# A change to a kernel

A Trainium2 kernel in Tile. Each change is traced through the code before it is run; then its result is given, and at the end why.

## The inputs

From the reference program:

~~~python
kernel_name = 'mk_gnn_preln_d4_gnn_r16_1abbb4'
~~~

The reference program's inputs, by name, type and shape:

~~~text
x: float32 [3125, 128]
src: int32 [100000]
dst: int32 [100000]
edge_attr_64: float32 [100000, 64]
edge_weight: float32 [100000]
L0_gnn_W: float32 [3, 128, 128]
L0_gnn_a_src: float32 [3, 128]
L0_gnn_a_dst: float32 [3, 128]
L0_gnn_b: float32 [3, 128]
L1_gnn_mW1: float32 [320, 128]
L1_gnn_mb1: float32 [128]
L1_gnn_mW2: float32 [128, 128]
L1_gnn_mb2: float32 [128]
L1_gnn_mW3: float32 [128, 128]
L1_gnn_mb3: float32 [128]
L1_gnn_uW1: float32 [256, 128]
L1_gnn_ub1: float32 [128]
L1_gnn_uW2: float32 [128, 128]
L1_gnn_ub2: float32 [128]
L1_gnn_gamma: float32 [128]
L1_gnn_beta: float32 [128]
L2_gnn_Wl0: float32 [128, 128]
L2_gnn_bl0: float32 [128]
L2_gnn_Wr0: float32 [128, 128]
L2_gnn_br0: float32 [128]
L2_gnn_att0: float32 [4, 32]
L2_gnn_bias0: float32 [128]
L2_gnn_g0: float32 [128]
L2_gnn_b0: float32 [128]
L2_gnn_Wl1: float32 [128, 128]
L2_gnn_bl1: float32 [128]
L2_gnn_Wr1: float32 [128, 128]
L2_gnn_br1: float32 [128]
L2_gnn_att1: float32 [4, 32]
L2_gnn_bias1: float32 [128]
L2_gnn_g1: float32 [128]
L2_gnn_b1: float32 [128]
L3_gnn_W1: float32 [128, 128]
L3_gnn_b1: float32 [128]
L3_gnn_g1: float32 [128]
L3_gnn_be1: float32 [128]
L3_gnn_W2: float32 [128, 128]
L3_gnn_b2: float32 [128]
L3_gnn_g2: float32 [128]
L3_gnn_be2: float32 [128]
~~~

## The kernel

This version passes the check below. Parts that the changes do not touch are left out, as marked.

~~~python
import math
from contextlib import ExitStack, contextmanager
import concourse.bass as bass
import concourse.tile as tile
from concourse import mybir
from concourse._compat import with_exitstack
F32 = mybir.dt.float32
BF16 = mybir.dt.bfloat16
I32 = mybir.dt.int32
AF = mybir.ActivationFunctionType
ALU = mybir.AluOpType
AX = mybir.AxisListType
# ... lines 13 to 15 left out
P = 128
C = 4
SL = C * P
# ... lines 19 to 23 left out
def general_path(ctx: ExitStack, tc: tile.TileContext, a: dict, out: bass.AP):
    nc = tc.nc
    N, D = a["x"].shape
    E, DE = a["edge_attr_64"].shape
    assert D == P and DE == RW - 4
    NT = -(-N // P)
    NL = N - (NT - 1) * P
    NP = NT * P
    EP = next(p for p in range(P - 1, 0, -1) if E % p == 0)
    J = E // EP
# ... lines 34 to 36 left out
    HEADS, HD = a["L2_gnn_att0"].shape
    LAYERS = a["L0_gnn_W"].shape[0]
    AW = D + HEADS
    const = ctx.enter_context(tc.tile_pool(name="const", bufs=1))
    node = ctx.enter_context(tc.tile_pool(name="node", bufs=1))
    dram = ctx.enter_context(tc.tile_pool(name="dram", bufs=1, space=DRAM))
    def bc(ap, shape):
        return ap.to_broadcast(shape)
    iota_row = const.tile([P, P], F32, name="iota_row")
    nc.gpsimd.iota(iota_row, pattern=[[1, P]], base=0, channel_multiplier=0,
                   allow_small_or_imprecise_dtypes=True)
    pidx = const.tile([P, 1], F32, name="pidx")
    nc.gpsimd.iota(pidx, pattern=[[0, 1]], base=0, channel_multiplier=1,
                   allow_small_or_imprecise_dtypes=True)
    ident = const.tile([P, P], F32, name="ident")
    nc.vector.tensor_scalar(ident, iota_row, pidx, None, ALU.is_equal)
    ident_bf = const.tile([P, P], BF16, name="ident_bf")
    nc.vector.tensor_copy(ident_bf, ident)
    ones = const.tile([P, P], F32, name="ones")
    nc.vector.memset(ones, 1.0)
    live = const.tile([P, 1], F32, name="live")
    nc.vector.tensor_scalar(live, pidx, float(NL), None, ALU.is_lt)
    def load_matrix(name, src):
        t = const.tile([src.shape[0], src.shape[1]], F32, name=name)
        nc.sync.dma_start(t, src)
        return t
    def load_column(name, src, n=P):
        t = const.tile([n, 1], F32, name=name)
        nc.sync.dma_start(t, bass.AP(tensor=src.tensor, offset=src.offset, ap=[[1, n], [1, 1]]))
        return t
    def load_row(name, src, n=P):
        t = const.tile([P, n], F32, name=name)
# ... lines 69 to 76 left out
    src_i = const.tile([P, NCH], I32, name="src_i")
    dst_l = const.tile([P, NCH], F32, name="dst_l")
    dst_bf = const.tile([P, NCH], BF16, name="dst_bf")
    wgt = const.tile([P, NCH], F32, name="wgt")
    tile_i = const.tile([1, G], I32, name="tile_i")
    rec = dram.tile([P * NCH, RW], F32, name="rec")
    with tc.tile_pool(name="sort", bufs=1) as sort, \
            tc.tile_pool(name="sort2", bufs=3) as sort2, \
            tc.tile_pool(name="sort_ps", bufs=1, space=PSUM) as sort_ps:
# ... lines 86 to 100 left out
        before = sort.tile([P, P], F32, name="before")
# ... lines 102 to 109 left out
        for t in range(NT):
            mask = sort2.tile([EP, J], F32, name="mask")
            nc.vector.tensor_scalar(mask, dtile, float(t), None, ALU.is_equal)
# ... lines 113 to 140 left out
        for t in range(NT):
            mask = sort2.tile([EP, J], F32, name="mask")
            nc.vector.tensor_scalar(mask, dtile, float(t), None, ALU.is_equal)
# ... lines 144 to 152 left out
        row = sort.tile([EP, J], I32, name="row")
        nc.vector.scalar_tensor_tensor(row, lane, float(NCH), slot_i, ALU.mult, ALU.add)
        ea = a["edge_attr_64"].rearrange("(p j) f -> p j f", p=EP)
        for j0 in range(0, J, JB):
            js = slice(j0, j0 + JB)
# ... lines 158 to 160 left out
            nc.scalar.copy(r[:, :, 4:RW], attr)
# ... lines 162 to 165 left out
            for j in range(JB):
                st = nc.gpsimd.indirect_dma_start(
                    out=rec, out_offset=bass.IndirectOffsetOnAxis(ap=row[:, j0 + j:j0 + j + 1], axis=0),
# ... lines 169 to 181 left out
    wp = ctx.enter_context(tc.tile_pool(name="wp", bufs=2))
    ps = ctx.enter_context(tc.tile_pool(name="ps", bufs=2, space=PSUM))
# ... lines 184 to 202 left out
    def normalized(Y, out_t):
# ... lines 204 to 207 left out
        nc.vector.tensor_sub(out_t, Y, bc(st[:, 0, :, None], [P, NT, D]))
        nc.vector.tensor_mul(sq, out_t, out_t)
# ... lines 210 to 213 left out
        nc.vector.tensor_mul(out_t, out_t, bc(st[:, 1, :, None], [P, NT, D]))
# ... lines 215 to 249 left out
        pt = ps.tile([P, SL], F32, name="bank")
# ... lines 251 to 256 left out
        pt = destination_rows(s)
# ... lines 258 to 262 left out
    def slot_by_node(s, weight):
        w = wp.tile([P, C, P], F32, name="w")
        for c in range(C):
            k = s * C + c
            if weight is None:
                nc.vector.tensor_scalar(w[:, c, :], iota_row, dst_l[:, k:k + 1], None, ALU.is_equal)
            else:
                nc.vector.tensor_scalar(w[:, c, :], iota_row, dst_l[:, k:k + 1], weight(c, k),
                                        ALU.is_equal, ALU.mult)
# ... lines 272 to 281 left out
    def segment_max(m, far, column):
        rows = ps.tile([P, SL], F32, name="rows")
        for c in range(C):
            nc.tensor.transpose(rows[:, c * P:(c + 1) * P], bc(column(c), [P, P]), ident)
        junk = wp.tile([P, SL], F32, name="junk")
        nc.vector.tensor_tensor_reduce(junk, far, rows, 1.0, -BIG, ALU.add, ALU.max, m)
# ... lines 288 to 370 left out
    def message_layer(H, deg):
# ... lines 372 to 396 left out
        for s in range(G):
# ... lines 398 to 401 left out
            nc.vector.tensor_scalar(at, destination_rows(s), pidx, None, ALU.is_equal)
# ... lines 403 to 405 left out
            et = ps.tile([DE, SL], F32, name="rows")
# ... lines 407 to 409 left out
            nc.scalar.copy(ets, et)
# ... lines 411 to 454 left out
    def dynamic_attention_layer(H, i):
# ... lines 456 to 465 left out
        att_h = const.tile([P, HEADS], F32, name=f"att_h{i}")
# ... lines 467 to 595 left out
F16 = mybir.dt.float16
U8 = mybir.dt.uint8
SP = mybir.EngineType.SP
NW = 16
FAR = 4096.0
SPREAD = 60.0
ER = 16
class Plan:
    def __init__(self, N, E, NT):
# ... lines 605 to 608 left out
        nw = -(-N // NW)
        self.nw = nw
        per = P // NW
        self.cw = []
        self.batches = []
        col = 0
        edges = [0, 1, 5, 13, NT]
        for b0, b1 in zip(edges, edges[1:]):
            c0, w0 = col, b0 * per
            for t in range(b0, b1):
                ws = range(t * per, min((t + 1) * per, nw))
                ks = [room(w * NW, (w + 1) * NW) for w in ws]
                if t > 0:
                    ks = [max(ks)] * len(ks)
                for w, k in zip(ws, ks):
                    self.cw.append((w, col, k))
                    col += k + k % 2
            self.batches.append((w0, min(b1 * per, nw), c0, col - c0))
        self.ccols = col
        self.ew = []
        col = 0
        for t in range(NT):
            cut = [0, 16, 48, 80, P] if t == 0 else [0, 64, P] if t < 3 else [0, P]
            for lo, hi in zip(cut, cut[1:]):
                lo, hi = t * P + lo, min(t * P + hi, nw * NW)
                k = room(lo, hi)
                self.ew.append((lo, hi, t, col, k))
                col += k
        self.ecols = col
@with_exitstack
def sorted_path(ctx: ExitStack, tc: tile.TileContext, a: dict, out: bass.AP, flag_out: bass.AP):
    nc = tc.nc
    N, D = a["x"].shape
    E, DE = a["edge_attr_64"].shape
    NT = -(-N // P)
    NL = N - (NT - 1) * P
    NP = NT * P
    EP = next(p for p in range(P - 3, 0, -1) if E % p == 0)
    J = E // EP
    HEADS, HD = a["L2_gnn_att0"].shape
    LAYERS = a["L0_gnn_W"].shape[0]
    HW = HD + 1
    AW = HEADS * HW
    plan = Plan(N, E, NT)
    NB = 2 * P
    KT = plan.ecols
    NE = len(plan.ew)
    const = ctx.enter_context(tc.tile_pool(name="f_const", bufs=1))
    dram = ctx.enter_context(tc.tile_pool(name="f_dram", bufs=1, space=DRAM))
    pools = []
    sm = ctx.enter_context(tc.tile_pool(name="f_sm", bufs=2))
    def bc(ap, shape):
        return ap.to_broadcast(shape)
    def bank(name):
        pool, bufs = pools[-1]
        return pool.tile([P, SL], F32, name=name, bufs=bufs.get(name, 2))
    @contextmanager
    def banks(name, **bufs):
        with tc.tile_pool(name=name, bufs=1, space=PSUM) as p:
            pools.append((p, bufs))
            yield
            pools.pop()
    iota_row = const.tile([P, P], F32, name="iota_row")
    nc.gpsimd.iota(iota_row, pattern=[[1, P]], base=0, channel_multiplier=0,
                   allow_small_or_imprecise_dtypes=True)
    pidx = const.tile([P, 1], F32, name="pidx")
    nc.gpsimd.iota(pidx, pattern=[[0, 1]], base=0, channel_multiplier=1,
                   allow_small_or_imprecise_dtypes=True)
    ident = const.tile([P, P], F32, name="ident")
    nc.vector.tensor_scalar(ident, iota_row, pidx, None, ALU.is_equal)
    ident_bf = const.tile([P, P], BF16, name="ident_bf")
    nc.vector.tensor_copy(ident_bf, ident)
    ones = const.tile([P, P], F32, name="ones")
    nc.vector.memset(ones, 1.0)
    ones_bf = const.tile([P, P], BF16, name="ones_bf")
    nc.vector.memset(ones_bf, 1.0)
    flags = const.tile([1, 8], F32, name="flags")
    nc.vector.memset(flags, 0.0)
    iota_key = const.tile([P, NT * NW], F16, name="iota_key")
    nc.gpsimd.iota(iota_key, pattern=[[1, NT * NW]], base=0, channel_multiplier=0,
# ... lines 689 to 694 stand in the diff
        nc.sync.dma_start(t, src)
        return t
    def load_column(name, src, n=P):
        t = weights[-1].tile([n, 1], F32, name=name)
        nc.sync.dma_start(t, bass.AP(tensor=src.tensor, offset=src.offset, ap=[[1, n], [1, 1]]))
        return t
    def load_row(name, src, n=P, parts=P):
        t = weights[-1].tile([parts, n], F32, name=name)
        nc.sync.dma_start(t, bass.AP(tensor=src.tensor, offset=src.offset, ap=[[0, parts], [1, n]]))
        return t
    def load_nodes(T):
        nc.vector.memset(T[:, NT - 1, :], 0.0)
        nc.scalar.dma_start(T[:, :NT - 1, :],
                            a["x"][:(NT - 1) * P, :].rearrange("(t p) f -> p t f", p=P))
        nc.scalar.dma_start(T[:NL, NT - 1, :], a["x"][(NT - 1) * P:, :])
    reads = []
    def at_register(row, i, span):
        (ld,), (r,) = nc.values_load_multi_w_load_instructions(
            row[0:1, i:i + 1], engines=[SP], min_val=0, max_val=E - span)
        if len(reads) >= 4:
            tc.add_manual_dep(ld.ins, reads[-4].ins.name,
                              mybir.DependencyInfo(mybir.DependencyClass.NoSync,
                                                   mybir.DependencyReason.DATA),
                              reason="registers are few")
        return r
    def transposed(Y, YT, name="D"):
        for t0 in range(0, NT, C):
            n = min(C, NT - t0)
            pt = bank(name)
            for i in range(n):
                nc.tensor.transpose(pt[:, i * P:(i + 1) * P], Y[:, t0 + i, :], ident)
            nc.vector.tensor_copy(YT[:, t0 * P:(t0 + n) * P], pt[:, :n * P])
        return YT
    def product(YT, W, use, name="D", n_max=C):
        width = W.shape[-1]
        for t0 in range(0, NT, n_max):
            n = min(n_max, NT - t0)
            pt = bank(name)[:, :n * width].rearrange("p (t f) -> p t f", f=width)
            for i in range(n):
                nc.tensor.matmul(pt[:, i, :], YT[:, (t0 + i) * P:(t0 + i + 1) * P], W,
                                 start=True, stop=True)
            use(t0, n, pt)
    def normalized(Y, out_t, sq):
        st = sm.tile([P, 2, NT], F32, name="ln_st")
        nc.vector.tensor_reduce(st[:, 0, :], Y, AX.X, ALU.add)
        nc.vector.tensor_scalar(st[:, 0, :], st[:, 0, :], 1.0 / D, None, ALU.mult)
        nc.vector.tensor_sub(out_t, Y, bc(st[:, 0, :, None], [P, NT, D]))
        nc.scalar.activation(sq, out_t, AF.Square)
        nc.vector.tensor_reduce(st[:, 1, :], sq, AX.X, ALU.add)
        nc.vector.tensor_scalar(st[:, 1, :], st[:, 1, :], 1.0 / D, EPS, ALU.mult, ALU.add)
        nc.scalar.activation(st[:, 1, :], st[:, 1, :], AF.Sqrt)
        nc.vector.reciprocal(st[:, 1, :], st[:, 1, :])
        nc.vector.tensor_mul(out_t, out_t, bc(st[:, 1, :, None], [P, NT, D]))
    def relu(Y):
        nc.vector.tensor_scalar(Y, Y, 0.0, None, ALU.max)
    ew_pool = ctx.enter_context(tc.tile_pool(name="f_ew", bufs=1))
    until_heads = ctx.enter_context(ExitStack())
    ew1_pool = until_heads.enter_context(tc.tile_pool(name="f_ew1", bufs=1, side="right"))
    base_c = ew_pool.tile([1, plan.nw], I32, name="base_c")
    base_e = ew_pool.tile([1, NE], I32, name="base_e")
    codes = dram.tile([E, 2], I32, name="codes")
    adj = dram.tile([NT, P, P // NW, NT * NW], F32, name="adj")
    kept = dram.tile([P, 3, plan.ccols], F32, name="kept")
    first_banks = ctx.enter_context(ExitStack())
    first_banks.enter_context(banks("f_ps0"))
    with tc.tile_pool(name="f_prep", bufs=1) as pp:
        dst_raw = pp.tile([EP, J], I32, name="dst_raw")
        nc.sync.dma_start(dst_raw, a["dst"].rearrange("(p j) -> p j", p=EP))
        src_raw = pp.tile([EP, J], I32, name="src_raw")
        nc.sync.dma_start(src_raw, a["src"].rearrange("(p j) -> p j", p=EP))
        ends_i = pp.tile([1, 2, EP], I32, name="ends_i")
        d = a["dst"]
        for i, at in enumerate((0, J - 1)):
            nc.scalar.dma_start(ends_i[:, i, :], bass.AP(tensor=d.tensor, offset=d.offset + at,
                                                         ap=[[0, 1], [J, EP]]))
        ends_f = pp.tile([1, 2, EP], F32, name="ends_f")
        nc.vector.tensor_copy(ends_f, ends_i)
        pt = bank("A")
        nc.tensor.matmul(pt[:, :EP], ones[0:1, :], ends_f[:, 0, :], start=True, stop=True)
        first = pp.tile([P, EP], F32, name="first")
        nc.vector.tensor_copy(first, pt[:, :EP])
        bound = pp.tile([P, 2], F32, name="bound")
        nc.gpsimd.iota(bound, pattern=[[NW * P, 2]], base=0, channel_multiplier=NW,
# ... lines 778 to 781 left out
        rows = a["dst"].rearrange("(b j) -> b j", j=J)
# ... lines 783 to 788 left out
        for i in range(2):
            found = pp.tile([P, J], I32, name=f"found{i}")
            nc.gpsimd.indirect_dma_start(
                out=found, out_offset=None, in_=rows,
# ... lines 793 to 812 left out
        for i, (lo, hi, _, _, k) in enumerate(plan.ew):
            lw, hw = lo // NW, hi // NW
            nc.gpsimd.tensor_scalar(ebase[:, i:i + 1], base[:, lw:lw + 1], float(E - k * P), None,
                                    ALU.min)
            nc.vector.tensor_scalar(over[:, plan.nw + i:plan.nw + i + 1], base[:, hw:hw + 1],
                                    base[:, lw:lw + 1], float(k * P), ALU.subtract, ALU.subtract)
        nc.vector.tensor_copy(base_e, ebase)
        nc.vector.tensor_reduce(flags[:, 0:1], over, AX.X, ALU.max)
        dst_f = pp.tile([EP, J], F32, name="dst_f")
        nc.vector.tensor_copy(dst_f, dst_raw)
        step = pp.tile([EP, J], F32, name="step")
        nc.vector.tensor_sub(step[:, :J - 1], dst_f[:, :J - 1], dst_f[:, 1:])
        back = pp.tile([EP, 1], F32, name="back")
        nc.vector.tensor_reduce(back, step[:, :J - 1], AX.X, ALU.max)
        nc.vector.tensor_scalar(back, back, 0.0, None, ALU.max)
        pt = bank("A")
        nc.tensor.matmul(pt[:1, :1], back, ones[:EP, 0:1], start=True, stop=True)
        nc.vector.tensor_copy(flags[:, 1:2], pt[:1, :1])
        nc.vector.tensor_sub(step[0:1, :EP - 1], ends_f[:, 1, :EP - 1], ends_f[:, 0, 1:])
        nc.vector.tensor_reduce(flags[:, 2:3], step[0:1, :EP - 1], AX.X, ALU.max)
        code = pp.tile([EP, J, 2], I32, name="code")
        wgt_raw = pp.tile([EP, J], F32, name="wgt_raw")
        nc.sync.dma_start(wgt_raw, a["edge_weight"].rearrange("(p j) -> p j", p=EP))
        nc.scalar.copy(code[:, :, 1].bitcast(F32), wgt_raw)
        nc.vector.scalar_tensor_tensor(code[:, :, 0], dst_f, 4096.0, src_raw, ALU.mult, ALU.add)
        nc.sync.dma_start(codes.rearrange("(p j) i -> p j i", p=EP), code)
    src_i = ew_pool.tile([P, KT], I32, name="src_i")
    one_wgt = ew1_pool.tile([P, KT, 2], F32, name="one_wgt")
    nc.vector.memset(one_wgt, 1.0)
    dst_l = ew_pool.tile([P, KT], F32, name="dst_l")
    dst_w = ew1_pool.tile([P, KT], F32, name="dst_w")
    def window_of(src, r, k):
        return src[bass.ds(r, P * k)].rearrange("(p k) -> p k", p=P)
    def load_edge_windows(pool):
        raw = pool.tile([P, KT], I32, name="raw", bufs=1)
        wraw = pool.tile([P, KT], F32, name="wraw", bufs=1)
        lo_r = pool.tile([P, KT], F32, name="lo_r", bufs=1)
        hi_r = pool.tile([P, KT], F32, name="hi_r", bufs=1)
        t_r = pool.tile([P, KT], F32, name="t_r", bufs=1)
        for i, (lo, hi, t, c0, k) in enumerate(plan.ew):
            cs = slice(c0, c0 + k)
            r = at_register(base_e, i, P * k)
            nc.sync.dma_start(src_i[:, cs], window_of(a["src"], r, k))
            nc.sync.dma_start(wraw[:, cs], window_of(a["edge_weight"], r, k))
            reads.append(nc.sync.dma_start(raw[:, cs], window_of(a["dst"], r, k)))
            nc.gpsimd.memset(lo_r[:, cs], float(lo))
            nc.gpsimd.memset(hi_r[:, cs], float(hi))
            nc.gpsimd.memset(t_r[:, cs], float(t * P))
        nc.vector.tensor_copy(one_wgt[:, :, 1], wraw)
        nc.vector.tensor_copy(dst_w, raw)
        nc.vector.tensor_tensor(lo_r, dst_w, lo_r, ALU.is_lt)
        nc.vector.tensor_tensor(hi_r, dst_w, hi_r, ALU.is_ge)
        nc.vector.tensor_add(lo_r, lo_r, hi_r)
        nc.vector.tensor_sub(dst_l, dst_w, t_r)
        nc.vector.scalar_tensor_tensor(dst_l, lo_r, FAR, dst_l, ALU.mult, ALU.add)
    def attention_layers(Z_out):
        with tc.tile_pool(name="f_cnt", bufs=1) as cp:
            count = cp.tile([P, NT, NP], U8, name="count")
            Z = cp.tile([P, NT, D], F32, name="Z")
            T = cp.tile([P, NT, D + 1], F32, name="T")
            load_nodes(Z)
            normalized(Z, Z, T[:, :, :D])
            relu(Z)
            ZT = cp.tile([P, NP], F32, name="ZT")
            transposed(Z, ZT)
            count_edges(count)
            load_nodes(Z_out)
            with tc.tile_pool(name="f_att", bufs=1) as ap:
                weights.append(ap)
                for l in range(LAYERS):
                    attention_layer(ap, l, count, Z, ZT, T)
            for t0 in range(0, NT, C):
                n = min(C, NT - t0)
                pt = bank("D")
                for i in range(n):
                    nc.tensor.transpose(pt[:, i * P:(i + 1) * P],
                                        ZT[:, (t0 + i) * P:(t0 + i + 1) * P], ident)
                nc.vector.tensor_add(Z_out[:, t0:t0 + n, :], Z_out[:, t0:t0 + n, :],
                                     pt[:, :n * P].rearrange("p (t f) -> p t f", f=D))
    n_key = NT * NW
# ... lines 893 to 899 stand in the diff
            nc.vector.memset(count[:, :, tail0:], 0)
            many = wp.tile([P, plan.nw], F32, name="many", bufs=1)
            below_255 = wp.tile([P, 1], F32, name="below_255", bufs=1)
            nc.vector.memset(below_255, -254.0)
            for w0, w1, c0, cols in plan.batches:
                code = wp.tile([P, cols, 2], I32, name="code", bufs=1)
                own = wp.tile([P, cols], F32, name="own", bufs=1)
                for w, col, k in plan.cw[w0:w1]:
                    r = at_register(base_c, w, P * k)
                    reads.append(nc.sync.dma_start(
                        code[:, col - c0:col - c0 + k, :],
                        codes[bass.ds(r, P * k), :].rearrange("(p k) i -> p k i", p=P)))
                    nc.gpsimd.memset(own[:, col - c0:col - c0 + k + k % 2], float(w))
                    if k % 2:
                        nc.gpsimd.memset(code[:, col - c0 + k:col - c0 + k + 1, :], 0)
                ti = wp.tile([P, cols], I32, name="ti", bufs=1)
                tf = wp.tile([P, cols], F32, name="tf", bufs=1)
                keep = wp.tile([P, 3, cols], F32, name="keep", bufs=2)
                key = keep[:, 0, :]
                low = wp.tile([P, cols], BF16, name="low", bufs=2)
                code_i = code[:, :, 0]
                nc.vector.tensor_scalar(ti, code_i, 16, None, ALU.logical_shift_right)
                nc.vector.tensor_tensor(own, ti, own, ALU.not_equal)
# ... lines 923 to 928 stand in the diff
                nc.vector.scalar_tensor_tensor(key, ti, float(NW), tf, ALU.mult, ALU.add)
                nc.scalar.copy(keep[:, 2, :], code[:, :, 1].bitcast(F32))
                nc.sync.dma_start(kept[:, :, c0:c0 + cols], keep)
                for w, col, k in plan.cw[w0:w1]:
                    pt = bank("ABC"[w % 3])
                    for k0 in range(0, k, 8):
                        kn = min(8, k - k0)
# ... lines 936 to 947 stand in the diff
                    nc.scalar.activation(junk, pt[:, :n_key], AF.Relu, bias=below_255,
                                         accum_out=many[:, w:w + 1])
            worst = wp.tile([P, 1], F32, name="worst", bufs=1)
            nc.vector.tensor_reduce(worst, many, AX.X, ALU.add)
            pt = bank("D")
            nc.tensor.matmul(pt[:1, :1], worst, ones[:, 0:1], start=True, stop=True)
            nc.vector.tensor_copy(flags[:, 3:4], pt[:1, :1])
            load_edge_windows(wp)
            for t in range(NT):
                own_t = count[:, t, t * P:(t + 1) * P]
                nc.vector.tensor_add(own_t, own_t, ident)
    def attention_layer(cp, l, count, Z, ZT, T):
        Wx = cp.tile([P, D + 1], F32, name="Wx")
        nc.scalar.dma_start(Wx[:, :D], a["L0_gnn_W"][l])
        bias = load_column("l0_b", a["L0_gnn_b"][l])
        wd = cp.tile([P, 1], F32, name="wd")
        for key, col in (("L0_gnn_a_src", Wx[:, D:D + 1]), ("L0_gnn_a_dst", wd)):
            v = load_row(key, a[key][l])
            nc.vector.tensor_mul(v, v, Wx[:, :D])
            nc.vector.tensor_reduce(col, v, AX.X, ALU.add)
        wd_b = cp.tile([P, P], F32, name="wd_b")
        nc.vector.tensor_copy(wd_b, bc(wd, [P, P]))
        s_src = cp.tile([P, NT], F32, name="s_src")
        def keep(t0, n, pt):
            nc.vector.tensor_copy(T[:, t0:t0 + n, :], pt)
        product(ZT, Wx, keep, n_max=3)
        nc.vector.tensor_copy(s_src, T[:, :, D])
        ext = cp.tile([P, 2], F32, name="ext")
        nc.vector.tensor_reduce(ext[:, 0:1], s_src, AX.X, ALU.max)
        nc.vector.tensor_reduce(ext[:, 1:2], s_src, AX.X, ALU.min)
        pt = bank("D")
        nc.tensor.transpose(pt[:1, :P], ext[:, 0:1], ident)
        nc.tensor.transpose(pt[:1, P:2 * P], ext[:, 1:2], ident)
        top = cp.tile([1, 2], F32, name="top")
        nc.vector.tensor_reduce(top[:, 0:1], pt[:1, :P], AX.X, ALU.max)
        nc.vector.tensor_reduce(top[:, 1:2], pt[:1, P:2 * P], AX.X, ALU.min)
        nc.vector.tensor_scalar(flags[:, 4 + l:5 + l], top[:, 0:1], top[:, 1:2], SPREAD,
                                ALU.subtract, ALU.subtract)
        pt = bank("D")
        nc.tensor.matmul(pt[:, 0:1], ones[0:1, :], top[:, 0:1], start=True, stop=True)
        most = cp.tile([P, 2], F32, name="most")
        nc.vector.tensor_copy(most[:, 0:1], pt[:, 0:1])
        nc.vector.tensor_scalar(most[:, 1:2], pt[:, 0:1], -SLOPE, None, ALU.mult)
        u = cp.tile([P, NT], F32, name="u")
        nc.scalar.activation(u, s_src, AF.Exp, bias=most[:, 1:2], scale=SLOPE)
        nc.vector.tensor_mul(T[:, :, :D], T[:, :, :D], bc(u[:, :, None], [P, NT, D]))
        nc.vector.tensor_copy(T[:, :, D], u)
        parts = [(0, 9), (9, 17), (17, NT)]
        for t0, t1 in parts:
            n = (t1 - t0) * P
            db = cp.tile([P, 9 * P], F32, name="db", bufs=2)
            for n0 in range(0, n, SL):
                n1 = min(n, n0 + SL)
                pt = bank("D")[:, :n1 - n0]
                nc.tensor.matmul(pt, wd_b, ZT[:, t0 * P + n0:t0 * P + n1], start=True, stop=True)
                nc.scalar.copy(db[:, n0:n1], pt)
            live = min(n, N - t0 * P)
            far = cp.tile([P, 2], F32, name="far", bufs=2)
            nc.vector.tensor_reduce(far[:, 0:1], db[:, :live], AX.X, ALU.max)
            nc.vector.tensor_reduce(far[:, 1:2], db[:, :live], AX.X, ALU.min)
            guard = cp.tile([P, 2], F32, name="guard", bufs=2)
            nc.vector.tensor_scalar(guard[:, 0:1], far[:, 0:1], most[:, 0:1], 0.0, ALU.add, ALU.max)
            nc.vector.tensor_scalar(guard[:, 1:2], guard[:, 0:1], SLOPE - 1.0, None, ALU.mult)
            spread = cp.tile([1, 2], F32, name="spread", bufs=2)
            nc.vector.tensor_scalar(spread[:, 0:1], far[0:1, 0:1], far[0:1, 1:2], top[:, 0:1],
                                    ALU.subtract, ALU.add)
            nc.vector.tensor_scalar(spread[:, 1:2], spread[:, 0:1], top[:, 1:2], SPREAD,
                                    ALU.subtract, ALU.subtract)
            nc.vector.tensor_max(flags[:, 4 + l:5 + l], flags[:, 4 + l:5 + l], spread[:, 1:2])
            accs = [bank(x) for x in "ABC"[:-(-(t1 - t0) // 3)]]
            for st in range(NT):
                p = cp.tile([P, 9 * P], F32, name="p", bufs=4)
                if st % 2:
                    nc.scalar.activation(p[:, :n], db[:, :n], AF.Relu, bias=s_src[:, st:st + 1])
                else:
                    nc.vector.tensor_scalar(p[:, :n], db[:, :n], s_src[:, st:st + 1], 0.0, ALU.add, ALU.max)
                nc.scalar.activation(p[:, :n], p[:, :n], AF.Exp, bias=guard[:, 1:2], scale=1.0 - SLOPE)
                nc.vector.tensor_mul(p[:, :n], p[:, :n], count[:, st, t0 * P:t1 * P])
                for i in range(t1 - t0):
                    acc = accs[i // 3][:, (i % 3) * (D + 1):(i % 3 + 1) * (D + 1)]
# ... lines 1028 to 1060 left out
    X = const.tile([P, NT, D], F32, name="X")
# ... lines 1062 to 1100 left out
    def norm_few(Y, n, out_t, func):
# ... lines 1102 to 1114 left out
        for i in range(n):
            nc.scalar.activation(out_t[:, i, :], Y[:, i, :], func, bias=mean[:, i:i + 1],
                                 scale=inv[:, i:i + 1])
        yield
    def turned(Y, n, out_t, copy):
        pt = node_bank()
        for i in range(n):
            nc.tensor.transpose(pt[:, i * P:(i + 1) * P], Y[:, i, :], ident)
        copy(out_t, pt[:, :n * P])
    def times(YT, W, n):
        pt = node_bank()
# ... lines 1126 to 1132 left out
    def parts_few(R, R3, t0, n):
        rest = few("rest", bufs=2)
        cols = slice(t0 * D, (t0 + n) * D)
        out3 = [r[:, cols].rearrange("p (t f) -> p t f", f=D) for r in R3]
        nc.scalar.copy(out3[0], R)
        nc.vector.tensor_sub(rest[:, :n, :], R, out3[0])
        yield
        nc.scalar.copy(out3[1], rest[:, :n, :])
        nc.vector.tensor_sub(rest[:, :n, :], rest[:, :n, :], out3[1])
        yield
        nc.scalar.copy(out3[2], rest[:, :n, :])
# ... lines 1144 to 1156 left out
    def gather(tab, g, j0, c0, n):
        for c in reversed(range(n)):
            nc.gpsimd.indirect_dma_start(
                out=g[:, j0 + c, :], out_offset=None, in_=tab,
                in_offset=bass.IndirectOffsetOnAxis(ap=src_i[:, c0 + c:c0 + c + 1], axis=0))
    def node_by_slot(c0, n):
        row = wk.tile([P, SL], BF16, name="row", bufs=4)
        nc.sync.dma_start(row[:, :n * P], bass.AP(tensor=place_d.tensor,
# ... lines 1165 to 1167 left out
        nc.vector.tensor_scalar(at[:, :n * P], row[:, :n * P], pidx, None, ALU.is_equal)
        return at
    def slot_by_node(c0, n):
        w = wk.tile([P, C, P], F32, name="w", bufs=3)
        nc.vector.tensor_tensor(w[:, :n, :], bc(iota_row[:, None, :], [P, n, P]),
                                bc(dst_l[:, c0:c0 + n, None], [P, n, P]), ALU.is_equal)
        return w
    def by_feature(pt, R3, t, at, g, j0, n, more=None):
# ... lines 1176 to 1180 left out
        for c in range(n):
            nc.tensor.matmul(pt[:, c * P:(c + 1) * P], g[:, j0 + c, :], ident,
# ... lines 1183 to 1224 left out
    def for_messages(t0, n, H, R3):
# ... lines 1226 to 1230 left out
        nc.scalar.copy(T[:, :n, :], times(ht, W1a, n))
# ... lines 1232 to 1236 left out
    def for_heads(t0, n, H, i_layer, R3):
        h = heads[i_layer]
        HT = few("HT", bufs=3)
        turned(H, n, flat_of(HT, n), nc.scalar.copy)
# ... lines 1241 to 1248 left out
    def for_convolution(t0, n, H, i_layer, T3):
        HT = few("HT", bufs=3)
        turned(H, n, flat_of(HT, n), nc.scalar.copy)
# ... lines 1252 to 1263 left out
    def after_messages(t0, n, S, H, R3):
# ... lines 1265 to 1268 left out
        turned(S, n, flat_of(ST, n), nc.scalar.copy)
# ... lines 1270 to 1276 left out
        turned(G, n, flat_of(GT, n), nc.scalar.copy)
        yield
        HT = few("HT", bufs=3)
        turned(H[:, t0:t0 + n, :], n, flat_of(HT, n), nc.scalar.copy)
        yield
        pt = node_bank()
# ... lines 1283 to 1313 left out
    def after_convolution(t0, n, acc, i_layer, T3):
        h = conv[i_layer]
        YT, Y = few("HT", bufs=3), few("Y", bufs=2)
        live = min(n * P, plan.nw * NW - t0 * P)
        if live < n * P:
            nc.vector.memset(flat_of(YT, n)[:, live:], 0.0)
        nc.scalar.copy(flat_of(YT, n)[:, :live], acc[:, :live])
        pt = bank("N")
# ... lines 1322 to 1341 left out
    def message_layer(H, R3):
# ... lines 1343 to 1345 left out
        def rest_of_group(i, t, c0, n, x1, first, last):
# ... lines 1347 to 1355 left out
            nc.scalar.copy(x2[:, :n, D:W], one_wgt[:, c0:c0 + n, :])
# ... lines 1357 to 1377 left out
        for i, (lo, hi, t, w0, k) in enumerate(plan.ew):
            r = at_register(base_e, i, P * k)
            ea = a["edge_attr_64"][bass.ds(r, P * k), :].rearrange("(p k) f -> p k f", p=P)
            for c0, n in chunks_of(w0, k):
# ... lines 1382 to 1388 left out
                j0 = j % ER
# ... lines 1390 to 1394 left out
                for q in range(pairs):
                    m = min(2, n - 2 * q)
                    nc.tensor.transpose(et[:m * DE, q * P:(q + 1) * P],
                                        er[:, j0 + 2 * q:j0 + 2 * q + m, :].rearrange("p c f -> p (c f)"),
# ... lines 1399 to 1450 left out
        pt = bank("N")
# ... lines 1452 to 1464 left out
        nc.sync.dma_start(lane_d, lanes[:, 0:2, :].rearrange("w i p -> w (i p)"))
        pt = bank("N")
        for i in range(2):
            nc.tensor.transpose(pt[:, i * NE:(i + 1) * NE], lanes[:, 2 + i, :], ident[:NE, :NE])
        nc.vector.tensor_copy(joins, pt[:, :2 * NE].rearrange("p (i w) -> p i w", w=NE))
        breaks["lane_d"] = lane_d
    def flat(ap):
        return ap.rearrange("p h k -> p (h k)")
    def run_maxima(i, k, S):
        fwd, bwd = runs_of(breaks["fwd"], i), runs_of(breaks["bwd"], i)
        lane = wk.tile([HEADS, 2 * P], F32, name="lane")
        ld = breaks["lane_d"]
        nc.sync.dma_start(lane, bass.AP(tensor=ld.tensor, offset=ld.offset + i * 2 * P,
                                        ap=[[0, HEADS], [1, 2 * P]]))
        F = wk.tile([P, HEADS, k + 2], F32, name="F")
        B = wk.tile([P, HEADS, k + 2], F32, name="B")
        def scan():
            nc.vector.tensor_tensor_scan(flat(F), fwd, flat(S), -BIG, ALU.add, ALU.max)
            nc.vector.tensor_tensor_scan(flat(B)[:, ::-1], bwd[:, ::-1], flat(S)[:, ::-1], -BIG,
                                         ALU.add, ALU.max)
        nc.vector.memset(S[:, :, 0:k + 2:k + 1], -BIG)
        scan()
        yield
        edge = bank("E")
        nc.tensor.matmul(edge[:HEADS, 0:P], F[:, :, k], ident, start=True, stop=True)
        nc.tensor.matmul(edge[:HEADS, P:2 * P], B[:, :, 1], ident, start=True, stop=True)
        run = wk.tile([HEADS, 2, P + 1], F32, name="run")
        nc.vector.memset(run[:, 0, 0:1], -BIG)
        nc.vector.memset(run[:, 1, P:], -BIG)
        nc.vector.tensor_tensor_scan(run[:, 0, 1:], lane[:, :P], edge[:HEADS, :P], -BIG, ALU.add, ALU.max)
        nc.vector.tensor_tensor_scan(run[:, 1, P - 1::-1], lane[:, :P - 1:-1],
                                     edge[:HEADS, 2 * P - 1:P - 1:-1], -BIG, ALU.add, ALU.max)
        yield
        pt = bank("E")
        nc.tensor.matmul(pt[:, 0:HEADS], run[:, 0, 0:P], ident[:HEADS, :HEADS], start=True, stop=True)
        nc.tensor.matmul(pt[:, HEADS:2 * HEADS], run[:, 1, 1:], ident[:HEADS, :HEADS],
                         start=True, stop=True)
        nc.vector.tensor_scalar(S[:, :, 0], pt[:, 0:HEADS], breaks["joins"][:, 0, i:i + 1], None, ALU.add)
        nc.vector.tensor_scalar(S[:, :, k + 1], pt[:, HEADS:2 * HEADS], breaks["joins"][:, 1, i:i + 1],
                                None, ALU.add)
        scan()
        nc.vector.tensor_max(F, F, B)
        nc.vector.tensor_sub(S[:, :, 1:k + 1], S[:, :, 1:k + 1], F[:, :, 1:k + 1])
    def adjacency(pool):
        for t in range(NT):
            ws = [c for c in plan.cw if c[0] // per == t]
            c0, cols = ws[0][1], ws[-1][1] + ws[-1][2] + ws[-1][2] % 2 - ws[0][1]
            pk = pool.tile([P, 3, cols], F32, name="pk", padded_shape=[P, 3, most_cols])
            nc.sync.dma_start(pk, kept[:, :, c0:c0 + cols])
            low = pool.tile([P, cols], BF16, name="low", padded_shape=[P, most_cols])
            w1 = pool.tile([P, cols], BF16, name="w1", padded_shape=[P, most_cols])
            w2 = pool.tile([P, cols], BF16, name="w2", padded_shape=[P, most_cols])
            w3 = pool.tile([P, cols], BF16, name="w3", padded_shape=[P, most_cols])
            yield
            nc.scalar.copy(low, pk[:, 1, :])
            nc.scalar.copy(w1, pk[:, 2, :])
            nc.vector.tensor_sub(pk[:, 2, :], pk[:, 2, :], w1)
            nc.scalar.copy(w2, pk[:, 2, :])
            nc.vector.tensor_sub(pk[:, 2, :], pk[:, 2, :], w2)
            nc.scalar.copy(w3, pk[:, 2, :])
            yield
            for w, col, k in ws:
                sums = bank("W")
                for k0 in range(0, k, C):
                    kn = min(C, k - k0)
                    j0 = col - c0 + k0
                    by_src = pool.tile([P, P, C], BF16, name="by_src")
                    even(by_src, iota_by, low, j0, kn, ALU.is_equal)
                    by_wgt = [pool.tile([P, P, C], BF16, name=f"by_wgt{q}") for q in range(3)]
                    for q, part in enumerate((w1, w2, w3)):
                        even(by_wgt[q], by_src, part, j0, kn, ALU.mult)
                    yield
                    by_key = pool.tile([P, C, n_key], BF16, name="by_key")
                    for i in reversed(range(kn)):
                        nc.vector.tensor_scalar(by_key[:, i, :], iota_key, pk[:, 0, j0 + i:j0 + i + 1],
                                                None, ALU.is_equal)
                    for i in range(kn):
                        for q in range(3):
                            nc.tensor.matmul(sums[:, :n_key], by_wgt[q][:, :, i], by_key[:, i, :],
                                             start=(k0 + i + q == 0),
# ... lines 1545 to 1556 stand in the diff
        def scored(i, S, gs):
            _, _, t, w0, k = plan.ew[i]
            for c0, n in chunks_of(w0, k):
                j0 = c0 - w0
                g = gp.tile([P, C, D], F32, name="g2", bufs=G2)
                gs.append(g)
                gather(tab, g, 0, c0, n)
                at = node_by_slot(c0, n)
                y1 = bank("A")
                by_feature(y1, R3, t, at, g, 0, n)
                low_y = wk.tile([P, SL], F32, name="low_y", bufs=3)
                nc.scalar.mul(low_y[:, :n * P], y1[:, :n * P], SLOPE)
                nc.vector.tensor_max(low_y[:, :n * P], y1[:, :n * P], low_y[:, :n * P])
                flush()
                def score(S=S, low_y=low_y, j0=j0, n=n):
                    sp = bank("sp")
                    for c in range(n):
                        nc.tensor.matmul(sp[:, c * HEADS:(c + 1) * HEADS], low_y[:, c * P:(c + 1) * P],
                                         att_h, start=True, stop=True)
                    nc.scalar.copy(S[:, :, 1 + j0:1 + j0 + n].rearrange("p h c -> p c h"),
                                   sp[:, :n * HEADS].rearrange("p (c h) -> p c h", h=HEADS))
                late.append(score)
                yield
        def flush():
            while late:
                late.pop()()
        def weighed(i, S, exs):
            k = plan.ew[i][4]
            yield from run_maxima(i, k, S)
            ex = wk.tile([P, k, HEADS], F32, name="ex", bufs=3)
            exs.append(ex)
            nc.scalar.activation(ex.rearrange("p k h -> p h k"), S[:, :, 1:k + 1], AF.Exp)
            yield
        def summed(i, exs, gs):
            _, _, t, w0, k = plan.ew[i]
            ex = exs[0]
            if i == first_of[t]:
                accs[t] = bank("C")
            acc = accs[t]
            for c0, n in chunks_of(w0, k):
                j0 = c0 - w0
                msg = wk.tile([P, C * HEADS, HW], F32, name="msg", bufs=3)
                e = ex[:, j0:j0 + n, :].rearrange("p c h -> p (c h)")
                w = slot_by_node(c0, n)
                nc.vector.tensor_mul(msg[:, :n * HEADS, :HD],
                                     gs[j0 // C][:, :n, :].rearrange("p c (h d) -> p (c h) d", d=HD),
                                     bc(e[:, :, None], [P, n * HEADS, HD]))
                nc.scalar.copy(msg[:, :n * HEADS, HD], e)
                for c in range(n):
                    nc.tensor.matmul(acc[:, :AW], w[:, c, :],
                                     msg[:, c * HEADS:(c + 1) * HEADS, :].rearrange("p h d -> p (h d)"),
                                     start=(i == first_of[t] and j0 + c == 0),
                                     stop=(i == last_of[t] and j0 + c == k - 1))
                if j0 + n == k and i == last_of[t]:
                    acc4 = acc[:, :AW].rearrange("p (h d) -> p h d", d=HW)
                    rd = wk.tile([P, HEADS, 1], F32, name="rd4")
                    nc.vector.tensor_scalar(rd, acc4[:, :, HD:], 1e-16, None, ALU.add)
                    nc.vector.reciprocal(rd, rd)
                    if t in start_of.values():
                        accs["Y"] = collected()
                    Y = accs["Y"]
                    nc.vector.tensor_mul(Y[:, t - start_of[t], :].rearrange("p (h d) -> p h d", d=HD),
                                         acc4[:, :, :HD], bc(rd, [P, HEADS, HD]))
                    if t in batch_of:
                        queue.append(after_heads(*batch_of[t], Y, i_layer, R3, T3))
                yield
        accs = {}
        steps = lambda i: -(-plan.ew[i][4] // C) if i < NE else 0
        opened = []
        weigh = []
        def in_turn(gens):
            for g in gens:
                yield from g
        for i in range(NE + 2):
            ahead, n_ahead = iter(()), 3
            S, gs, exs = None, [], []
            if i < NE:
                S = wk.tile([P, HEADS, plan.ew[i][4] + 2], F32, name="S", bufs=3)
                ahead, n_ahead = scored(i, S, gs), steps(i)
            newest = opened[-1:] if 0 < i <= NE else []
            older = opened[:len(opened) - len(newest)]
            apart = steps(i - 1) + steps(i) + steps(i + 1) < G2 if i else False
# ... lines 1639 to 1662 left out
    def convolution_layer(i_layer, T, T3):
        for t in range(NT):
            nw = min(per, plan.nw - t * per)
            A = gp.tile([P, per, NT, NW], F32, name="A", bufs=4)
# ... lines 1667 to 1671 left out
            for st in range(NT):
                nc.tensor.matmul(acc[:, i * P:i * P + nw * NW].rearrange("p (w d) -> p w d", d=NW),
# ... lines 1674 to 1679 left out
    with tc.tile_pool(name="f_mid", bufs=1) as mid:
        R3 = [mid.tile([P, NT * D], BF16, name=f"R3{i}") for i in range(3)]
        with tc.tile_pool(name="f_big1", bufs=1) as big, tc.tile_pool(name="f_g1", bufs=2) as gp, \
                tc.tile_pool(name="f_wk1", bufs=2) as wk:
# ... lines 1684 to 1701 left out
        with tc.tile_pool(name="f_g2", bufs=2) as gp, tc.tile_pool(name="f_wk2", bufs=2) as wk, \
                banks("f_ps2", A=2, E=1, C=1, N=1, W=1):
            with tc.tile_pool(name="f_adj", bufs=2) as pool:
# ... lines 1705 to 1718 left out
    with tc.tile_pool(name="f_g3", bufs=1) as gp, banks("f_ps3", C=4, N=4):
# ... lines 1720 to 1722 left out
    bad = const.tile([1, 1], F32, name="bad")
    nc.vector.tensor_reduce(bad, flags, AX.X, ALU.max)
    nc.vector.tensor_scalar(bad, bad, 0.0, None, ALU.is_gt)
    bad_i = const.tile([1, 1], I32, name="bad_i")
# ... lines 1727 to 1729 left out
def kernel_body(ctx: ExitStack, tc: tile.TileContext, a: dict, out: bass.AP):
# ... lines 1731 to 1734 left out
    with tc.tile_pool(name="flag", bufs=1) as fp:
# ... lines 1736 to 1740 left out
def kernel(**inputs):
# ... lines 1742 to 1747 left out
    for name, v in inputs.items():
        v = _np.ascontiguousarray(v)
        arrays[f"in_{name}_dram"] = v
        args[name] = nc.dram_tensor(f"in_{name}_dram", v.shape, mybir.dt.from_np(v.dtype),
                                    kind="ExternalInput").ap()
    shape = tuple(inputs["x"].shape)
    out = nc.dram_tensor("out_0_dram", shape, F32, kind="ExternalOutput").ap()
# ... lines 1755 to 1758 left out
~~~

## The check

Each version is built for the chip and then run in the instruction-level simulator with its race detector on. The run must end, and the outputs must be finite and agree with the reference within bounds. A version can fail by a data race, a semaphore race, a deadlock, NaN or inf, wrong values, a read of memory that it has not written, or a refusal by the build. The simulator fills memory that was never written with NaN and refuses most reads of bytes that still belong to an earlier tile. Tile gives a tile its slot at its first write; tiles of one tag take their slots in the order in which the code first writes them, while other ready work may be reordered; a deadlock over slots is found when the kernel is built. The race detector takes semaphore waits and drains, with what follows from them, as order. Queue order serves between TensorE's matmuls and transposes, except in the row-tile case below; on another engine it does not order a compute instruction's write after an earlier compute instruction's read, whatever the distance. It also counts as data races, when nothing orders them, two engines on one PSUM bank and 32-partition quadrant, reads included; two matmuls from different row tiles of one tiling mode into one bank and quadrant; and two Pool instructions in which different Q7 cores both read or both write the same 16 partitions, the cores being counted from each operand's start partition. A wait on an engine's compute instruction covers its earlier compute instructions. Most reads of SBUF or PSUM bytes last written under another tensor's name are refused, padding included.

## Change 1, to the kernel above

~~~diff
--- before.py
+++ after.py
@@ -689,6 +689,8 @@
                    allow_small_or_imprecise_dtypes=True)
     iota_by = const.tile([P, P, 8], BF16, name="iota_by")
     nc.vector.tensor_copy(iota_by, bc(iota_row[:, :, None], [P, P, 8]))
+    iota_kby = const.tile([P, NT * NW, C], F16, name="iota_kby")
+    nc.vector.tensor_copy(iota_kby, bc(iota_key[:, :, None], [P, NT * NW, C]))
     weights = []
     def load_matrix(name, src):
         t = weights[-1].tile([src.shape[0], src.shape[1]], F32, name=name)
@@ -893,7 +895,8 @@
     per = P // NW
     def even(out_t, a_t, row, j0, n, op):
         n += n % 2
-        nc.vector.tensor_tensor(out_t[:, :, :n], a_t[:, :, :n], bc(row[:, None, j0:j0 + n], [P, P, n]), op)
+        nc.vector.tensor_tensor(out_t[:, :, :n], a_t[:, :, :n],
+                                bc(row[:, None, j0:j0 + n], [P, a_t.shape[1], n]), op)
     def count_edges(count):
         with tc.tile_pool(name="f_cw", bufs=2) as wp:
             tail0 = plan.nw * NW
@@ -923,6 +926,8 @@
                 nc.vector.tensor_scalar(ti, code_i, 127, None, ALU.bitwise_and)
                 nc.vector.scalar_tensor_tensor(keep[:, 1, :], own, FAR, ti, ALU.mult, ALU.add)
                 nc.vector.tensor_copy(low, keep[:, 1, :])
+                key16 = wp.tile([P, cols], F16, name="key16", bufs=2)
+                nc.scalar.copy(key16, key)
                 nc.vector.tensor_scalar(ti, code_i, 12, NW - 1, ALU.logical_shift_right, ALU.bitwise_and)
                 nc.vector.tensor_copy(tf, ti)
                 nc.vector.tensor_scalar(ti, code_i, 7, 31, ALU.logical_shift_right, ALU.bitwise_and)
@@ -936,12 +941,12 @@
                         j0 = col - c0 + k0
                         by_src = wp.tile([P, P, 8], BF16, name="by_src", bufs=3)
                         even(by_src, iota_by, low, j0, kn, ALU.is_equal)
-                        for i in range(kn):
-                            by_key = wp.tile([P, n_key], BF16, name="by_key", bufs=6)
-                            nc.vector.tensor_scalar(by_key, iota_key, key[:, j0 + i:j0 + i + 1], None,
-                                                    ALU.is_equal)
-                            nc.tensor.matmul(pt[:, :n_key], by_src[:, :, i], by_key,
-                                             start=(k0 + i == 0), stop=(k0 + i == k - 1))
+                        for i0 in range(0, kn, C):
+                            by_key = wp.tile([P, n_key, C], BF16, name="by_key", bufs=3)
+                            even(by_key, iota_kby, key16, j0 + i0, min(C, kn - i0), ALU.is_equal)
+                            for i in range(i0, min(i0 + C, kn)):
+                                nc.tensor.matmul(pt[:, :n_key], by_src[:, :, i], by_key[:, :, i - i0],
+                                                 start=(k0 + i == 0), stop=(k0 + i == k - 1))
                     nc.scalar.copy(count[:, :, w * NW:(w + 1) * NW],
                                    pt[:, :n_key].rearrange("p (t d) -> p t d", d=NW))
                     junk = wp.tile([P, n_key], BF16, name="junk")
@@ -1545,12 +1550,12 @@
                                              stop=(k0 + i == k - 1 and q == 2))
                     if k0 + kn < k:
                         yield
-                rows = pool.tile([P, n_key], F32, name="rows")
+                rows = pool.tile([P, n_key], F32, name="rows", bufs=1)
                 nc.scalar.copy(rows, sums[:, :n_key])
                 nc.sync.dma_start(adj[t, :, w % per, :], rows)
                 yield
     most_cols = max(sum(c[2] + c[2] % 2 for c in plan.cw if c[0] // per == t) for t in range(NT))
-    G2 = 20
+    G2 = 19
     def dynamic_attention_layer(i_layer, R3, T3, beside):
         tab, att_h = tab2[i_layer], heads[i_layer]["att"]
         late = []
~~~

### Trace

1. The diff, hunk by hunk.
 - Constants: new `iota_kby`, `[P, NT*NW, C]` F16, in pool `f_const`, filled on VectorE from `iota_key`.
 - `even`: the broadcast of `row` takes its middle size from `a_t.shape[1]` instead of `P`.
 - `count_edges`, batch part: new `key16`, `[P, cols]` F16, `bufs=2`, written by `nc.scalar.copy(key16, key)`, placed between the write of `low` and the shifts of `ti`.
 - `count_edges`, window part: `by_key` becomes `[P, n_key, C]` with `bufs=3` (was `[P, n_key]`, `bufs=6`). One `even` makes up to four keys, and four matmuls read `by_key[:, :, i - i0]`. PSUM banks A, B and C are unchanged.
 - `adjacency`: tag `rows` goes to `bufs=1`.
 - `G2` goes from 20 to 19.

2. `iota_kby`. Its source `iota_key` is written by `nc.gpsimd.iota(iota_key, ...)` just above, under its own name, before the copy in program order. The dependency is between two engines on a tracked tile, so Tile places the wait. Values run from 0 to NT*16-1. The line `parts = [(0, 9), (9, 17), (17, NT)]` with at most three accumulators of three tiles per part keeps NT at 26 or less, so the largest value is at most 415. F16 holds every integer up to 2048, so this constant is exact.

3. `even`. Old callers pass `iota_by` `[P, P, 8]` or `by_src` `[P, P, C]`, where `shape[1]` is 128 as before. The new caller passes `iota_kby`, where `shape[1]` is NT*16 = `n_key`. Output `by_key[:, :, :n]`, input `iota_kby[:, :, :n]` and the broadcast all come to `[128, n_key, n]`. The shapes agree.

4. Loop of `i0` by hand, with k = 11. First trip: k0 = 0, kn = 8. i0 = 0 gives n = 4, reading `key16` columns j0..j0+3, with matmuls i = 0..3 reading slices 0..3. i0 = 4 gives n = 4, with i = 4..7 reading slices 0..3. Last trip: k0 = 8, kn = 3, i0 = 0, n = 3 rounded to 4 by `n += n % 2`. It reads one padding column, which lies inside `cols` because `col += k + k % 2`. The fourth slice is written but feeds no matmul. `start` is true only at k0 + i = 0 and `stop` only at k0 + i = k - 1 = 10. The accumulation group keeps its borders.

5. Is the strided moving operand allowed? `by_key[:, :, i - i0]` steps 4 BF16 elements along the free dimension with partitions on dim 0, as `by_src[:, :, i]` steps 8 on the stationary side. The output is `n_key` ≤ 416 FP32 columns, inside one 2 KiB bank. It fits.

6. `key16`. Who writes the bytes it reads, and when? The lines of one batch after the change, in order:
 - `keep = wp.tile([P, 3, cols], F32, name="keep", bufs=2)` and `key = keep[:, 0, :]`
 - `nc.vector.scalar_tensor_tensor(keep[:, 1, :], own, FAR, ti, ALU.mult, ALU.add)` writes row 1 and is the first write of the tile
 - `nc.vector.tensor_copy(low, keep[:, 1, :])`
 - `nc.scalar.copy(key16, key)` reads row 0
 - two shifts of `ti` with the copy to `tf`
 - `nc.vector.scalar_tensor_tensor(key, ti, float(NW), tf, ALU.mult, ALU.add)` is the only write of row 0
 
 The read stands four instructions before the write. `key` is a view, so no earlier value is bound to it. Could Tile repair that by reordering? It derives dependencies from the traced order. Copy then write on row 0 is write-after-read, so the write is made to follow the copy. The order is wrong on every schedule.

7. What lies in row 0 at that moment? First batch (t = 0): slot 0 of `keep`, a fresh tile of a fresh pool `f_cw`. Row 0 was not written under this tile: it is either untouched memory (NaN) or bytes left by a tile of the closed `f_prep`. Second batch: slot 1, the same. Third batch: slot 0 again, whose row 0 holds the keys of batch one under the earlier tile's ownership. Fourth: slot 1 likewise. Every one of the four batches of `edges = [0, 1, 5, 13, NT]` reads bytes that this tile has not written, and the first trip suffices.

8. Would the effect be harmless otherwise? No: `even(by_key, iota_kby, key16, ...)` compares against this content, so NaN would give all-zero one-hots and leftovers would give wrong counts. The refused or unwritten read is met before either.

9. `rows` with `bufs=1`. Written by `nc.scalar.copy(rows, ...)`, read by the DMA to `adj`. The next window's copy waits for that DMA through the tile release. Only time is lost.

10. `G2 = 19`. It bounds tag `g2` and the test `apart = ... < G2`. The use of `apart` lies in lines left out, so a slot deadlock here cannot be judged.

11. Space. `iota_kby` adds NT*128 bytes, at most 3328. `by_key` goes from 12*n_key to 24*n_key bytes, at most 4992 more, plus `key16` at 4 bytes per column. In the layer with `g2`, 2048 bytes and one `rows` slot (64*NT) come off. The totals rest on N, E and left-out lines and cannot be formed.

12. Weighing. A refusal for space or a slot deadlock in the build would come earlier, but no printed line shows either. The certain fault is `nc.scalar.copy(key16, key)` before row 0 of `keep` has any writer, in the first batch, on every schedule. The forecast is a failure by a read of memory not yet written or still holding another tile's data.

Verdict before the run: it reads memory that it has not written, or goes out of bounds (chance of passing: 2 in 100).

### Result

The version read memory that it had not written, or went out of bounds.

~~~text
RuntimeError: Attempt to read data for sbuf tensor keep_608 (id: 59) accessed memory that's uninitialized
~~~

## Trying a fix

Step 6 of the trace found this fault: `keep_608` is the tile `keep`, and the uninitialized bytes are its row 0, which `nc.scalar.copy(key16, key)` reads ahead of its only writer. The repair has to supply that copy after the `scalar_tensor_tensor` into `key`.

~~~diff
--- before.py
+++ after.py
@@ -927,10 +927,10 @@
                 nc.vector.scalar_tensor_tensor(keep[:, 1, :], own, FAR, ti, ALU.mult, ALU.add)
                 nc.vector.tensor_copy(low, keep[:, 1, :])
-                key16 = wp.tile([P, cols], F16, name="key16", bufs=2)
-                nc.scalar.copy(key16, key)
                 nc.vector.tensor_scalar(ti, code_i, 12, NW - 1, ALU.logical_shift_right, ALU.bitwise_and)
                 nc.vector.tensor_copy(tf, ti)
                 nc.vector.tensor_scalar(ti, code_i, 7, 31, ALU.logical_shift_right, ALU.bitwise_and)
                 nc.vector.scalar_tensor_tensor(key, ti, float(NW), tf, ALU.mult, ALU.add)
+                key16 = wp.tile([P, cols], F16, name="key16", bufs=2)
+                nc.scalar.copy(key16, key)
                 nc.scalar.copy(keep[:, 2, :], code[:, :, 1].bitcast(F32))
                 nc.sync.dma_start(kept[:, :, c0:c0 + cols], keep)
~~~

After the move, `key16` reads row 0 once the keys stand there. A key is at most 31 * 16 + 15 = 511, exact in F16, and the padding columns are zeroed in `code`. The build got as far as simulation, so space and slots were accepted, and the move adds no tile. What remains is a later fault that the early stop hid, likely around `G2 = 19` in left-out lines; that weighs little. Chance of passing: 88 in 100.

The patched version passed the check.

The run confirms the moved copy under the check; the patched version was not run on a chip. The patch cures the fault: `key16` now takes the keys of its own batch, and the copy waits for a value that it needs. No part of the change is given up. `rows` with `bufs=1`, the new `by_key` and `G2 = 19` passed together, and no run tested one alone. The forecast's worry over `G2 = 19` was a guess at left-out lines.

## Why change 1 failed

The rule is the check's: most reads of bytes never written are refused, and this copy's read is one of them. Tile keeps the traced order of a read and a write of the same bytes, so here the reader traced first is not supplied by the later writer, and a write to another row of the tile does not help. Before the change the readers of `key`, the `tensor_scalar` calls that made `by_key` and the DMA to `kept`, all stood below its writer.

A chip would be harmed too (not run): the code shows `key16` filled with leftovers. The comparison with `iota_kby` would then put counts under wrong keys or none, and `count` weights the attention sums.

The trace in hindsight. The forecast was right. Step 6 decided it, by listing the batch's lines in order. Step 7 left open whether the first batch meets "untouched memory (NaN)" or bytes left by a tile; the message says uninitialized. Step 7 claims too much in one detail: `cols` is computed per batch, so row 0 in the third batch need not cover the same bytes as row 0 of batch one and may also take in its other rows. The verdict does not rest on that.

Step 10, on `apart` and `G2 = 19`, and step 11, on space, rested on left-out lines. The failing run already got past the build, which settles both the slot deadlock and the space doubt. The patched version keeps `G2 = 19`, `rows` with `bufs=1`, the new `by_key` and `iota_kby`, and passed with them.

To carry over. When a change adds a read of part of a tile, such as a converted copy of one row, find the line that writes those very bytes of that same tile and check that the read stands after it. A tile made anew in each loop trip needs that write to that trip's own tile, ahead of the read; a write to an earlier trip's tile does not count. A write to another row of the tile does not count, and dependency tracking keeps the traced order.
